# A change to a kernel

A Trainium2 kernel in raw Bass for eight cores. Each change is traced through the code before it is run; then its result is given, and at the end why.

## The inputs

From the reference program:

~~~python
kernel_name = 'mk_conv_seq_d2_conv_nchw512_594d44'
~~~

The reference program's inputs, by name, type and shape, before any split over the cores:

~~~text
x: float32 [8, 512, 32, 32]
L0_conv_w_qkv: float32 [1536, 512]
L0_conv_w_proj: float32 [512, 512]
L0_conv_gamma: float32 [512]
L0_conv_beta: float32 [512]
L1_conv_norm_w: float32 [512]
L1_conv_norm_b: float32 [512]
L1_conv_qkv_w: float32 [1536, 512]
L1_conv_qkv_b: float32 [1536]
L1_conv_proj_w: float32 [512, 512]
L1_conv_proj_b: float32 [512]
~~~

## The kernel

This version passes the check below. Parts that the changes do not touch are left out, as marked.

~~~python
import math
from contextlib import ExitStack
import concourse.bass as bass
import concourse.mybir as mybir
import numpy as np
F32 = mybir.dt.float32
F16 = mybir.dt.float16
ALU = mybir.AluOpType
ACT = mybir.ActivationFunctionType
AX = mybir.AxisListType
CORES = 8
LAYERS = 2
P = 128
HALF = 64
COLS = 512
GROUP = 64
EPS = 1e-5
WEIGHT_SCALE = 16.0
SHIFT_UNIT = 1024.0
HEADROOM = 256.0
SLOTS = 32
QK_FIRST = (3, 1, 1)
OPEN_V_FROM = 2
OPEN_MAX_SLOTS = (0, 4)
B_SLOTS = ((5, 12), (1, 12), (0, 12), (0, 10))
SHIFT_B = (12, 12, 12, 12)
A_SLOTS = ((15, 28), (13, 27), (13, 27))
SHIFT_A = (28, 28, 27)
# ... lines 29 to 35 stand in the diff
OPEN_WEIGHT_MAXIMA = {1: 0, 3: 1, 5: 2, 7: 3}
X_SUM_PAIR = 3
X_SUM_SLOTS = {18: 0, 20: 1, 22: 2, 24: 3}
X_SQUARE_SLOTS = {13: 0, 17: 1, 21: 2, 25: 3}
QKV, PROJ = "qkv", "proj"
# ... lines 41 to 47 left out
def build_program():
    C, N = 512, 1024
    CT = C // P
    PAIRS = CT
    MT = N // P
    NH = N // COLS
    QT = COLS // P
    PW = 3 * P
    ATT = PAIRS * SLOTS
    UNITS = ATT // MT
    RING = 4
    EXP_SCALE = float(HALF) ** -0.5 / WEIGHT_SCALE ** 2
    UNSCALE = 1.0 / WEIGHT_SCALE ** 2
    SHIFT_BONUS = math.log(HEADROOM) / EXP_SCALE / SHIFT_UNIT
    VW, VL = 136, 72
# ... lines 63 to 69 left out
    items = []
    for L in range(LAYERS):
        items += [("v", L, 0, 1)]
        for p in range(PAIRS):
            if p < PAIRS - 1:
                items += [("qk", L, p + 1, k) for k in range(4)]
            else:
                items += [("v", L, p, 1)]
            if p:
# ... lines 79 to 91 stand in the diff
        for part in range(2):
            maxima += [("max", L, 0, 0, nt, mh) for nt in range(part * QT, (part + 1) * QT) for mh in range(2)]
            maxima += [("shift", L, 0, 0, part)]
        for p in range(PAIRS):
# ... lines 96 to 98 left out
    MAX_INDEX = {m: n for n, m in enumerate(maxima)}
    SHIFTS = {m: n for n, m in enumerate(m for m in maxima if m[0] == "shift")}
    def side_slots(p):
        looks = p < PAIRS - 1
        maxes = {t: [] for t in range(SLOTS)}
        first, to = B_SLOTS[p]
# ... lines 105 to 107 left out
        products = {t: [] for t in range(SLOTS)}
        evict = {t: [] for t in range(SLOTS)}
# ... lines 110 to 126 left out
        def deal(its, size, first, last):
            pieces = [(it, k) for it in its for k in range(size)]
            for t, (k0, k1) in spread(len(pieces), first, last).items():
                parts = {}
                for it, k in pieces[k0:k1]:
# ... lines 132 to 144 stand in the diff
        return (it[0], L, *it[1:])
    Q0, Q1, K0, K1 = ("q", 0), ("q", 1), ("k", 0), ("k", 1)
    OPEN_MADE = {it: n for n, it in enumerate([Q0, K0, K1, Q1, "v"])}
    open_acts = [("high", Q0, 0), ("high", K0, 0), ("high", K1, 0), ("high", K0, 1), ("high", K1, 1),
                 ("whole", K0), ("whole", K1), ("high", Q0, 1), ("whole", Q0), ("high", Q1, 0), ("whole", Q1),
# ... lines 150 to 153 left out
    OPEN_REST = {it: n for n, it in enumerate(open_rests)}
    ACTS, LOWS, RESTS = len(open_acts), len(open_lows), len(open_rests)
    WEIGHTS = {(*at, t): (name, k) for at, name, slots in WEIGHT_SETS for k, t in enumerate(slots)}
    in_time = [((QKV, 0, p), k) for p in range(2) for k in range(CT)] + [WEIGHTS[at] for at in sorted(WEIGHTS)]
    W_DONE = {it: n + 1 for n, it in enumerate(in_time)}
    with ExitStack() as ctx:
        def sb(name, shape, dt):
            return ctx.enter_context(nc.sbuf_tensor(name, shape, dt))
        def bank(name):
            return ctx.enter_context(nc.psum_tensor(name, [P, COLS], F32))
        def sem(name):
            return ctx.enter_context(nc.semaphore(name))
# ... lines 166 to 169 left out
        x_f32 = sb("x_f32", [P, CT, N], F32)
        x_hi = sb("x_hi", [P, CT, N], F16)
        x_lo = sb("x_lo", [P, CT, N], F16)
# ... lines 173 to 179 left out
        p_lo = sb("p_lo", [P, 2, MT, COLS], F16)
        h_f32 = xy = p_f32
        assert (RING, 2 * COLS) == (CT, N)
        o_pair = sb("o_pair", [P, MT, P], F32)
        o_hi = sb("o_hi", [P, CT, N], F16)
        o_lo = sb("o_lo", [P, CT, N], F16)
        o_hi_f32, o_lo_f32 = (t[:, :, :].rearrange("p c n -> p (c n)").bitcast(F32) for t in (o_hi, o_lo))
# ... lines 187 to 193 stand in the diff
        params = sb("params", [P, 8 * CT], F32)
        no_bias = sb("no_bias", [P, 1], F32)
        qkv_bias, proj_bias = params[:, 0:3 * CT], params[:, 3 * CT:4 * CT]
        gain = (params[:, 4 * CT:5 * CT], params[:, 6 * CT:7 * CT])
        offset = (params[:, 5 * CT:6 * CT], params[:, 7 * CT:8 * CT])
# ... lines 199 to 207 stand in the diff
        square = [sb(f"square{n}", [P, CT], F32) for n in range(2)]
        var = [sb(f"var{n}", [P, CT], F32) for n in range(2)]
        rstd = [sb(f"rstd{n}", [P, CT], F32) for n in range(2)]
# ... lines 211 to 214 left out
        res_bias = sb("res_bias", [P, CT], F32)
        minus_half = sb("minus_half", [P, CT], F32)
        s_bank = [bank("s_bank0"), bank("s_bank1")]
        m_bank = [bank("m_bank0"), bank("m_bank1")]
        o_bank = [bank("o_bank0"), bank("o_bank1")]
        g_bank = [bank("g_bank0"), bank("g_bank1")]
        open_bank = {Q0: o_bank[0], Q1: o_bank[1], K0: g_bank[0], K1: g_bank[1], "v": s_bank[1]}
        x_loaded = [sem(f"x_loaded{k}") for k in range(CT)]
        w_loaded = [sem(f"w_loaded{k}") for k in range(CT)]
        pair_loaded = [sem(f"pair_loaded{p}") for p in range(1, PAIRS)]
        next_loaded = [sem(f"next_loaded{n}") for n in range(2)]
        proj_loaded, params_loaded = sem("proj_loaded"), sem("params_loaded")
        const_step, const_ready, params_ready = sem("const_step"), sem("const_ready"), sem("params_ready")
# ... lines 228 to 234 stand in the diff
        rows_joined = sem("rows_joined")
        shift_placed = [sem("shift_placed0"), sem("shift_placed1")]
        late_shift_placed = sem("late_shift_placed")
# ... lines 238 to 246 stand in the diff
        rstd_ready = [sem(f"rstd_ready{n}") for n in range(2)]
        norm_ready = sem("norm_ready")
        out_ready, stored = sem("out_ready"), sem("stored")
        block = ctx.enter_context(nc.Block())
        def own(h):
            return slice(h * HALF, (h + 1) * HALF)
        def shift_row(h):
            return HALF if h == 0 else 0
        def half_cols(nh):
            return slice(nh * COLS, (nh + 1) * COLS)
# ... lines 257 to 263 stand in the diff
            return y[:, :, :].rearrange("p a n -> p (a n)")[:, (p - 2) * CT * PW:(p - 1) * CT * PW]\
                .rearrange("p (k n) -> p k n", k=CT)
        def pair_cols(p):
            return slice(p * PW, (p + 1) * PW)
# ... lines 268 to 271 left out
        def bias(L, column, rows=slice(0, P)):
            return qkv_bias[rows, column:column + 1] if L else no_bias[rows, :]
        POOL_RESTS = ATT // 2 - 1
# ... lines 275 to 283 left out
        def _(sp):
# ... lines 285 to 335 left out
            for k in range(CT):
                sp.dma_start(stage(0, 0)[:, k, :], w_qkv[0][k * P:(k + 1) * P, pair_cols(0)]).then_inc(w_loaded[k], 16)
                sp.dma_start(x_f32[:, k, :], x[k * P:(k + 1) * P, :]).then_inc(x_loaded[k], 16)
# ... lines 339 to 341 left out
                    .then_inc(pair_loaded[p - 1], 16)
            load_proj(0, 0)
            open_layer(0)
# ... lines 345 to 352 stand in the diff
        @block.gpsimd
        def _(pool):
            steps = [0]
            def step(ins):
                steps[0] += 1
                ins.then_inc(const_step, 1)
# ... lines 359 to 384 left out
            def open_layer(L):
                for n, it in enumerate(open_rests):
                    what = it if it == "v" else it[0]
                    if n:
                        pool.wait_ge(open_rest, L * RESTS + n)
                    pool.wait_ge(open_act, L * ACTS + max(OPEN_ACT[("whole", what)],
                                                          OPEN_ACT[("high", "v") if it == "v" else ("high", *it)]) + 1)
                    if it == "v":
                        ins = pool.tensor_tensor(v[:, 0, 0:QT, :, VL:VL + HALF],
                                                 open_whole["v"].rearrange("p (m h d) -> p m h d", m=QT, h=2),
                                                 v[:, 0, 0:QT, :, 0:HALF], ALU.subtract)
                    else:
                        (which, nh), h = open_part(what), it[1]
                        upper, lower, rows = ((q_a, q_b, own(h)), (k_a, k_a, own(1 - h)))[which]
                        ins = pool.tensor_tensor(lower[rows, 0, h, half_cols(nh)], open_whole[what][own(h), :],
                                                 upper[own(h), 0, h, half_cols(nh)], ALU.subtract)
                    ins.then_inc(open_rest, 1)
                pool.wait_ge(open_rest, (L + 1) * RESTS)
# ... lines 403 to 420 stand in the diff
            x_rest(2)
            open_layer(1)
            low_parts(1)
        @block.tensor
        def _(pe):
# ... lines 426 to 428 left out
            def v_terms(p, mt):
                rows, terms = slice(mt * P, (mt + 1) * P), []
# ... lines 431 to 434 left out
            def proj_terms(ot, nh, c0, c1):
                cols, terms = half_cols(nh), []
                for c in range(c0, c1):
                    wh, wl = w_hi[:, c, proj_cols(ot)], w_lo[:, c, proj_cols(ot)]
                    terms += [(wh, o_hi[:, c, cols]), (wh, o_lo[:, c, cols]), (wl, o_hi[:, c, cols])]
                return terms
            def claim(item):
                n = INDEX[item]
                if n >= 2:
                    pe.wait_ge(*free(items[n - 2]))
            def products(item, k0=0, k1=None):
                what, L, a, b = item
                g = bank_of(item)
                areas = [g[:, :]]
                if what == "qk":
                    terms = [t for k in range(CT) for t in qkv_terms(a, b // 2, k, half_cols(b % 2))]
# ... lines 451 to 458 stand in the diff
                    claim(item)
                for k in range(k0, k1):
                    last = pe.matmul(areas[k // run], *terms[k], start=(k % run == 0), stop=(k % run == run - 1))
                if k1 == len(terms):
                    last.then_inc(g_made, 1)
            def maximum(item):
                what, L, p, h, *rest = item
                n = MAX_INDEX[item]
                if n >= 2:
                    pe.wait_ge(max_read, n - 1)
                m = m_bank[n % 2]
                if what == "shift":
                    pe.wait_ge(rows_joined, SHIFTS[item] + 1)
# ... lines 472 to 483 stand in the diff
                    last = pe.transpose(g[:, j * P:(j + 1) * P], o_pair[:, half * QT + j, :], ident[:, :])
                last.then_inc(g_made, 1)
            def scores(L, T):
                p, h, nh, mt = T // SLOTS, (T % SLOTS) // (NH * MT), (T // MT) % NH, T % MT
# ... lines 488 to 492 left out
                if G >= 2:
                    pe.wait_ge(p_made, G - 1)
                if T % (NH * MT) == 0:
                    pe.wait_ge(shift_placed[h], 16 * (L * PAIRS + p + 1))
# ... lines 497 to 509 left out
            def weighted_sum(L, u, q):
                p, h, buf = u // 4, (u // 2) % 2, u % 2
                st, o, U = p % 2, o_bank[buf], L * UNITS + u
                if q == 0:
                    pe.wait_ge(p_rest, L * POOL_RESTS + (MT // 2) * (u + 1))
                    if U >= 2:
                        pe.wait_ge(o_read, U - 1)
                    if u == 0:
                        pe.wait_ge(open_rest, L * RESTS + OPEN_REST["v"] + 1)
                    if u % 4 == 0:
                        pe.wait_ge(*free(("v", L, p, 1)))
                c = q * (HALF + 1)
                for mt in range(MT):
                    hi, lo = p_hi[:, buf, mt, q * P:(q + 1) * P], p_lo[:, buf, mt, q * P:(q + 1) * P]
                    pe.matmul(o[:, c:c + HALF + 1], hi, v[:, st, mt, h, 0:HALF + 1], start=(mt == 0), stop=False)
                    pe.matmul(o[:, c:c + HALF], hi, v[:, st, mt, h, VL:VL + HALF], start=False, stop=False)
                    last = pe.matmul(o[:, c:c + HALF + 1], lo, v[:, st, mt, h, 0:HALF + 1], start=False,
                                     stop=(mt == MT - 1))
                if q == QT - 1:
                    last.then_inc(o_made, 1)
            def last_sum(L, mt):
                p, u = PAIRS - 1, UNITS - 1
                st, o, buf, h = p % 2, o_bank[u % 2], u % 2, 1
                if mt == 0:
                    pe.wait_ge(o_read, (L + 1) * UNITS - 2)
                if mt >= MT - 2:
                    pe.wait_ge(p_rest_last, 2 * L + mt - (MT - 2) + 1)
                elif mt % 2 == 0:
                    pe.wait_ge(p_rest, L * POOL_RESTS + (MT // 2) * u + mt // 2 + 1)
                for q in range(QT):
                    c, first, last = q * (HALF + 1), mt == 0 and q == 0, mt == MT - 1 and q == QT - 1
                    hi, lo = p_hi[:, buf, mt, q * P:(q + 1) * P], p_lo[:, buf, mt, q * P:(q + 1) * P]
                    pe.matmul(o[:, c:c + HALF + 1], hi, v[:, st, mt, h, 0:HALF + 1], start=first, stop=False,
                              skip_group_check=True)
                    pe.matmul(o[:, c:c + HALF], hi, v[:, st, mt, h, VL:VL + HALF], start=False, stop=False,
                              skip_group_check=True)
                    ins = pe.matmul(o[:, c:c + HALF + 1], lo, v[:, st, mt, h, 0:HALF + 1], start=False, stop=last,
                                    skip_group_check=True)
                if mt == MT - 1:
                    ins.then_inc(o_made, 1)
            def open_products(L, it, k):
                which, nh = open_part(it)
                terms = qkv_terms(0, which, k, half_cols(nh))
                for n, term in enumerate(terms):
                    last = pe.matmul(open_bank[it][:, :], *term, start=(k == 0 and n == 0),
                                     stop=(k == CT - 1 and n == len(terms) - 1))
                if k == CT - 1:
                    last.then_inc(open_made, 1)
            def open_layer(L):
                for k in range(CT):
                    pe.wait_ge(w_low, W_DONE[(QKV, L, 0), k])
# ... lines 561 to 567 stand in the diff
                if L:
                    pe.wait_ge(p_made, L * ATT)
                terms = [t for j in range(QT) for t in v_terms(0, j)]
                run, done = len(terms) // QT, 0
# ... lines 572 to 594 left out
            def attend(L):
                for p in range(PAIRS):
                    maxes, side, _ = SIDE[p]
                    for t in range(SLOTS):
                        T = p * SLOTS + t
                        scores(L, T)
                        for m in maxes[t]:
# ... lines 602 to 659 stand in the diff
                target, source = weight_parts(name, k, w_hi)
                act.activation(target, source, ACT.Copy, scale=WEIGHT_SCALE).then_inc(w_high, 1)
            def later_weights(name, k):
                if name[0] == PROJ:
# ... lines 664 to 666 left out
                else:
                    act.wait_ge(next_loaded[name[2] % 2], 16 * (name[2] // 2 + 1))
                    act.wait_ge(g_made, INDEX[("v", 0, name[2], 1)] + 1)
                weights_high(name, k)
            def open_layer(L):
                for n, (what, it, *h) in enumerate(open_acts):
# ... lines 673 to 688 left out
                    ins.then_inc(open_act, 1)
                evict(("v", L, 0, 1))
            def evict(item):
                what, L, a, b = item
                act.wait_ge(g_made, INDEX[item] + 1)
                g, cols = bank_of(item), half_cols(b % 2)
                if what == "qk":
                    which, st = b // 2, a % 2
                    for h in range(2):
                        last = act.activation((q_a, k_a)[which][own(h), st, h, cols], g[own(h), :], ACT.Identity,
                                              bias=bias(L, which * CT + a, own(h)))
                    last.then_inc(g_high, 1)
                elif what == "v":
                    act.activation(v[:, a % 2, 4 * b:4 * b + 4, :, 0:HALF],
# ... lines 703 to 713 stand in the diff
                act.wait_ge(s_made, G + 1)
                if T % MT == 0 and U >= 2:
                    act.wait_ge(o_made, U - 1)
                if T % 2 == 0 and j >= RING:
                    act.wait_ge(p_rest, L * POOL_RESTS + j - RING + 1)
                act.activation(p_f32[:, j % RING, half_cols(T % 2)], s[:, :], ACT.Exp, scale=EXP_SCALE)
                act.activation(p_hi[:, u % 2, T % MT, :], s[:, :], ACT.Exp, scale=EXP_SCALE).then_inc(p_made, 1)
            def squares_of_x(k):
                act.activation(y[:, k, :], x_f32[:, k, :], ACT.Square, accum_out=x_sums[:, 1, k:k + 1])\
                    .then_inc(x_squared, 1)
            def attend(L):
                for p in range(PAIRS):
                    evictions = SIDE[p][2]
                    for t in range(SLOTS):
                        for it in evictions[t]:
                            evict(of_layer(L, it))
                        if (L, p, t) in WEIGHTS:
# ... lines 731 to 748 stand in the diff
                act.activation(x_hi[:, k, :], x_f32[:, k, :], ACT.Identity, scale=norm_a[1][:, k:k + 1],
                               bias=norm_b[1][:, k:k + 1]).then_inc(x_high, 1)
            for k in range(CT):
                act.wait_ge(w_loaded[k], 16)
                weights_high((QKV, 0, 0), k)
                act.wait_ge(x_loaded[k], 16)
                act.activation(x_hi[:, k, :], x_f32[:, k, :], ACT.Copy).then_inc(x_high, 1)
            act.wait_ge(const_ready, 1)
# ... lines 757 to 769 stand in the diff
            open_layer(1)
            attend(1)
            close(1)
        @block.vector
        def _(dve):
            def weights_low(name, k):
                high, source = weight_parts(name, k, w_hi)
                target, _ = weight_parts(name, k, w_lo)
                dve.wait_ge(w_high, W_DONE[name, k])
                dve.scalar_tensor_tensor(out=target, in0=source, scalar=WEIGHT_SCALE, in1=high, op0=ALU.mult,
                                         op1=ALU.subtract).then_inc(w_low, 1)
            def qk_low(L, p, which, nh, h, source):
                upper, lower, rows = ((q_a, q_b, own(h)), (k_a, k_a, own(1 - h)))[which]
                c, cols = which * CT + p, half_cols(nh)
# ... lines 784 to 786 left out
            def v_low(p, half, source):
                return dve.tensor_tensor(v[:, p % 2, 4 * half:4 * half + 4, :, VL:VL + HALF],
                                         source[:, :].rearrange("p (m h d) -> p m h d", m=4, h=2),
                                         v[:, p % 2, 4 * half:4 * half + 4, :, 0:HALF], ALU.subtract)
# ... lines 791 to 801 stand in the diff
                        last = qk_low(L, a, b // 2, b % 2, h, g)
                elif what == "v":
                    last = v_low(a, b, g)
                else:
                    last = dve.scalar_tensor_tensor(out=o_lo[:, a, cols], in0=g[:, :], scalar=bias(L, 2 * CT + a),
                                                    in1=o_hi[:, a, cols], op0=ALU.add, op1=ALU.subtract)
                last.then_inc(g_free, 1)
# ... lines 809 to 827 left out
            def divide(L, u):
                h, nh, U, p = (u // 2) % 2, u % 2, L * UNITS + u, u // 4
                dve.wait_ge(o_made, U + 1)
                if u % 4 == 0 and U:
                    dve.wait_ge(g_made, INDEX[("turn", L, p - 1, 1) if p else ("turn", L - 1, PAIRS - 1, 1)] + 1)
                o = o_bank[u % 2][:, 0:QT * (HALF + 1)].rearrange("p (q d) -> p q d", d=HALF + 1)
                dve.reciprocal(recip[:, u % 2, :], o[:, :, HALF]).then_inc(o_recip, 1)
                dve.wait_ge(o_recip, U + 1)
                dve.tensor_tensor(o_pair[:, nh * QT:(nh + 1) * QT, own(h)], o[:, :, 0:HALF],
                                  recip[:, u % 2, :].unsqueeze(2).to_broadcast([P, QT, HALF]), ALU.mult)\
                    .then_inc(o_read, 1)
# ... lines 839 to 851 left out
            def attend(L):
                for p in range(PAIRS):
                    maxes_at, _, evictions = SIDE[p]
                    for t in range(SLOTS):
                        T = p * SLOTS + t
                        if T == OPEN_MAX_SLOTS[1]:
                            join_rows(("shift", L, 0, 0, 1))
                        if t == SHIFT_B[p]:
                            join_rows(("shift", L, p, 1, 0))
                        if p < PAIRS - 1 and t == SHIFT_A[p]:
                            join_rows(("shift", L, p + 1, 0, 0))
                        for m in maxes_at[t]:
# ... lines 864 to 869 stand in the diff
                            k = X_SUM_SLOTS[t]
                            dve.tensor_reduce(x_sums[:, 0, k:k + 1], x_f32[:, k, :], AX.X, ALU.add).then_inc(x_summed, 1)
                        if (L, p, t - 1) in WEIGHTS:
                            weights_low(*WEIGHTS[L, p, t - 1])
            def last_rest(L, T):
                u, j = T // MT, T // 2
# ... lines 876 to 912 stand in the diff
                link(dve.tensor_copy(mean[n][:, :, :], means))
# ... lines 914 to 939 stand in the diff
                link(dve.scalar_tensor_tensor(out=total, in0=off, scalar=float(N), in1=sv, op0=ALU.mult, op1=ALU.add),
                     dve.tensor_tensor(sq, sq, a, ALU.mult),
                     dve.tensor_tensor(res_bias[:, :], off, proj_bias[:, :], ALU.add))
                link(dve.tensor_tensor(cr, total, sv, ALU.add),
                     dve.tensor_tensor(sq, sq, x_sums[:, 1, :], ALU.add))
                link(dve.tensor_tensor(cr, cr, off, ALU.mult))
                dve.tensor_tensor(sums1[:, 1, :], sq, cr, ALU.add).then_inc(sums_ready, 1)
            def residual(ot):
                dve.scalar_tensor_tensor(out=x_f32[:, ot, :], in0=y[:, ot, :], scalar=norm_a[0][:, ot:ot + 1],
                                         in1=x_f32[:, ot, :], op0=ALU.mult, op1=ALU.add).then_inc(x1_made, 1)
# ... lines 950 to 957 left out
            def normalise(ot):
                dve.wait_ge(x1_made, ot + 1)
                dve.tensor_scalar(h_f32[:, ot, :], x_f32[:, ot, :], norm_a[1][:, ot:ot + 1], norm_b[1][:, ot:ot + 1],
                                  ALU.mult, ALU.add).then_inc(h_made, 1)
            def x_rest(k):
                dve.wait_ge(h_made, k + 1)
                dve.wait_ge(x_high, CT + k + 1)
                dve.tensor_tensor(x_lo[:, k, :], h_f32[:, k, :], x_hi[:, k, :], ALU.subtract).then_inc(x_low, 1)
            for k in range(CT):
                weights_low((QKV, 0, 0), k)
                dve.wait_ge(x_high, k + 1)
                dve.tensor_tensor(x_lo[:, k, :], x_f32[:, k, :], x_hi[:, k, :], ALU.subtract).then_inc(x_low, 1)
            dve.wait_ge(const_ready, 1)
            dve.wait_ge(params_loaded, 16)
            dve.tensor_scalar(qkv_bias, qkv_bias, WEIGHT_SCALE, None, ALU.mult).then_inc(params_ready, 1)
# ... lines 973 to 982 stand in the diff
            residual(1)
            factors1()
# ... lines 985 to 990 left out
            normalise(3)
            x_rest(CT - 1)
# ... lines 993 to 1001 stand in the diff
    from concourse.bass_utils import run_bass_kernel_spmd
    x = np.asarray(x)
# ... lines 1004 to 1021 left out
~~~

## The check

Each version is built for the chip and then run in the instruction-level simulator with its race detector on. The run must end, and the outputs must be finite and agree with the reference within bounds. A version can fail by a data race, a semaphore race, a deadlock, NaN or inf, wrong values, a read of memory that it has not written, or a refusal by the build. The simulator fills memory that was never written with NaN and refuses most reads of bytes that still belong to an earlier tile.

## Change 1, to the kernel above

~~~diff
--- before.py
+++ after.py
@@ -29,7 +29,19 @@
 TURN_SLOTS = (None, (14, 16), (13, 15), (10, 11))
 V_SLOTS = ((16, 25), (16, 30), (18, 30))
 LAST_V_SLOTS = (0, 5)
-PART_SLOTS = (13, 28)
+HELD = ((0, 1), (1, 1), (0, 0))
+HELD_SLOTS = (14, 28)
+LATE_SUM_SLOTS = {26: (0,), 27: (1,), 28: (2, 3)}
+LATE_DIVIDE_SLOT, LATE_TURN_SLOT = 29, 30
+PROJ_ORDER = ((0, 0), (1, 0), (3, 0), (2, 0), (0, 1), (1, 1), (2, 1), (3, 1))
+ACT_READS = (("y", 0, 0), ("square", 0, 0), ("y", 1, 0), ("square", 1, 0), ("turn", 1), ("y", 3, 0), ("square", 3, 0),
+             ("y", 2, 0), ("square", 2, 0), ("y", 0, 1), ("square", 0, 1), ("y", 2, 1), ("y", 1, 1), ("y", 3, 1),
+             ("square", 1, 1))
+DVE_READS = (("cross", 0, 0), ("cross", 1, 0), ("turn", 1), ("cross", 3, 0), ("cross", 2, 0), ("cross", 1, 1),
+             ("cross", 0, 1), ("cross", 3, 1), ("cross", 2, 1), ("square", 2, 1), ("square", 3, 1))
+CROSS_FIRST = ((1, 1), (3, 1))
+X1_BIAS_PAIR = 1
+X1_BIAS_SLOTS = {11: 0, 13: 1, 15: 2, 17: 3}
 SUM_SLOTS = {2: 0, 3: 1, 5: 2, 7: 3}
 LAST_SUM_SLOTS = {29: (0,), 30: (1,), 31: (2, 3)}
 OPEN_WEIGHT_ACTS = {8: 0, 9: 1, 10: 2, 12: 3}
@@ -79,13 +91,11 @@
                 items += [("turn", L, p - 1, half) for half in range(NH)]
             if p < PAIRS - 1:
                 items += [("v", L, p + 1, half) for half in range(2 if p < PAIRS - 2 else 1)]
-            if p == PAIRS - 1:
-                items += [("part", L, ot, nh) for ot in range(CT) for nh in range(NH)]
         items += [("turn", L, PAIRS - 1, half) for half in range(NH)]
-        items += [("final", L, ot, nh) for ot in range(CT) for nh in range(NH)]
     INDEX = {item: n for n, item in enumerate(items)}
-    DVE_FREES = {item: n for n, item in enumerate(i for i in items if i[0] != "part")}
-    ACT_FREES = {item: n for n, item in enumerate(i for i in items if i[0] == "part")}
+    PROJ_INDEX = {it: n for n, it in enumerate(PROJ_ORDER)}
+    ACT_READ = {it: n + 1 for n, it in enumerate(i for i in ACT_READS if i[0] != "turn")}
+    DVE_READ = {it: n + 1 for n, it in enumerate(i for i in DVE_READS if i[0] != "turn")}
     HIGHS = {item: n for n, item in enumerate(i for i in items if i[0] in ("qk", "v", "turn"))}
     maxima = []
     for L in range(LAYERS):
@@ -132,13 +142,14 @@
                     parts.setdefault(it, []).append(k)
                 for it, ks in parts.items():
                     products[t].append((it, ks[0], ks[-1] + 1))
-                    if ks[-1] + 1 == size:
+                    if ks[-1] + 1 == size and it[0] != "held":
                         evict[t + 1].append(it)
         if p < PAIRS - 1:
             deal([("v", p + 1, half) for half in range(2 if p < PAIRS - 2 else 1)], 4 * 3 * CT, *V_SLOTS[p])
         if p == PAIRS - 1:
             deal([("v", p, 1)], 4 * 3 * CT, *LAST_V_SLOTS)
-            deal([("part", ot, nh) for ot in range(CT) for nh in range(NH)], 3 * (CT - 1), *PART_SLOTS)
+            for n, (ot, nh) in enumerate(HELD):
+                deal([("held", ot, nh)], 3 * (CT - 1), HELD_SLOTS[0] + 5 * n, HELD_SLOTS[0] + 5 * n + 4)
         return maxes, products, evict
     SIDE = [side_slots(p) for p in range(PAIRS)]
     def of_layer(L, it):
@@ -187,7 +198,6 @@
         open_whole = {it: o_hi_f32[:, n * COLS:(n + 1) * COLS] for n, it in enumerate((Q0, Q1, K0, K1))}
         open_whole["v"] = o_lo_f32[:, 0:COLS]
         y = sb("y", [P, CT, N], F32)
-        squares = p_lo[:, :, :, :].rearrange("p b (t c) n -> p (b t) (c n)", c=N // COLS)
         rows_ident = sb("rows_ident", [P, MT + P], F32)
         row_max, ident, full_rows = rows_ident[:, 0:MT], rows_ident[:, MT:MT + P], rows_ident[:, 0:P]
         group_mean = sb("group_mean", [P, P], F32)
@@ -199,9 +209,10 @@
         maxes = sb("maxes", [P, 2, 2, MT], F32)
         shift_rows = sb("shift_rows", [MT, 3, P], F16)
         recip = sb("recip", [P, 2, QT], F32)
-        sums0 = sb("sums0", [P, 3, CT], F32)
+        sums0 = sb("sums0", [P, NH, 2, CT], F32)
         sums1 = sb("sums1", [P, 2, CT], F32)
         x_sums = sb("x_sums", [P, 2, CT], F32)
+        xy_sums = sb("xy_sums", [P, NH, CT], F32)
         xy_sum = sb("xy_sum", [P, CT], F32)
         y_sum, plain, plain_sq, cross = (sb(name, [P, CT], F32) for name in ("y_sum", "plain", "plain_sq", "cross"))
         mean = [sb(f"mean{n}", [P, 2, CT], F32) for n in range(2)]
@@ -228,7 +239,8 @@
         w_high, w_low, x_high, x_low = sem("w_high"), sem("w_low"), sem("x_high"), sem("x_low")
         x_low_pool = sem("x_low_pool")
         open_made, open_act, open_low, open_rest = sem("open_made"), sem("open_act"), sem("open_low"), sem("open_rest")
-        g_made, g_high, g_free, g_free_act = sem("g_made"), sem("g_high"), sem("g_free"), sem("g_free_act")
+        g_made, g_high, g_free = sem("g_made"), sem("g_high"), sem("g_free")
+        proj_made, act_read, dve_read = sem("proj_made"), sem("act_read"), sem("dve_read")
         q_copied = [sem(f"q_copied{h}") for h in range(2)]
         k_copied = [sem(f"k_copied{h}") for h in range(2)]
         max_made, max_read = sem("max_made"), sem("max_read")
@@ -238,9 +250,8 @@
         s_made, p_made, p_rest, p_rest_last = sem("s_made"), sem("p_made"), sem("p_rest"), sem("p_rest_last")
         o_made, o_recip, o_read = sem("o_made"), sem("o_recip"), sem("o_read")
         links = sem("links")
-        y_made, x1_made, h_made = sem("y_made"), sem("x1_made"), sem("h_made")
-        squared, x_squared, x_summed = sem("squared"), sem("x_squared"), sem("x_summed")
-        xy_made, xy_summed, xy_own = sem("xy_made"), sem("xy_summed"), sem("xy_own")
+        x1_made, h_made, x1_biased = sem("x1_made"), sem("h_made"), sem("x1_biased")
+        x_squared, x_summed = sem("x_squared"), sem("x_summed")
         sums_ready = sem("sums_ready")
         mean_made = [sem(f"mean_made{n}") for n in range(2)]
         var_ready = [sem(f"var_ready{n}") for n in range(2)]
@@ -257,7 +268,12 @@
         def bank_of(item):
             return g_bank[INDEX[item] % 2]
         def free(item):
-            return (g_free_act, ACT_FREES[item] + 1) if item[0] == "part" else (g_free, DVE_FREES[item] + 1)
+            return g_free, INDEX[item] + 1
+        def proj_bank(L, ot, nh):
+            first = INDEX[("turn", L, PAIRS - 1, 1)] % 2
+            if nh:
+                return (m_bank + s_bank)[ot]
+            return g_bank[first] if ot % 2 == 0 else g_bank[1 - first]
         def stage(L, p):
             if L or p < 2:
                 return w_in[:, p % 2, :, :]
@@ -345,8 +361,7 @@
             attend(0)
             open_layer(1)
             attend(1)
-            for n in range(CT * NH):
-                ot, nh = n // NH, n % NH
+            for n, (ot, nh) in enumerate(PROJ_ORDER):
                 sp.wait_ge(out_ready, n + 1)
                 sp.dma_start(out[ot * P:(ot + 1) * P, half_cols(nh)], y[:, ot, half_cols(nh)]).then_inc(stored, 16)
             sp.wait_ge(stored, 16 * CT * NH)
@@ -403,18 +418,12 @@
             def root(n):
                 pool.wait_ge(var_ready[n], 1)
                 pool.tensor_tensor(rstd[n][:, :], var[n][:, :], minus_half[:, :], ALU.pow).then_inc(rstd_ready[n], 1)
-            def x_times_y(ot):
-                pool.wait_ge(y_made, NH * (ot + 1))
-                pool.tensor_tensor(xy[:, ot, :], x_f32[:, ot, :], y[:, ot, :], ALU.mult).then_inc(xy_made, 1)
             def x_rest(k):
                 pool.wait_ge(h_made, k + 1)
                 pool.wait_ge(x_high, CT + k + 1)
                 pool.tensor_tensor(x_lo[:, k, :], h_f32[:, k, :], x_hi[:, k, :], ALU.subtract).then_inc(x_low_pool, 1)
             open_layer(0)
             low_parts(0)
-            pool.wait_ge(p_rest, POOL_RESTS)
-            for ot in range(CT - 1):
-                x_times_y(ot)
             for n in range(2):
                 root(n)
             x_rest(1)
@@ -451,8 +460,6 @@
                 elif what == "v":
                     terms = [t for j in range(4) for t in v_terms(a, 4 * b + j)]
                     areas = [g[:, j * P:(j + 1) * P] for j in range(4)]
-                else:
-                    terms = proj_terms(a, b, *((0, CT - 1) if what == "part" else (CT - 1, CT)))
                 run = len(terms) // len(areas)
                 k1 = len(terms) if k1 is None else k1
                 if k0 == 0:
@@ -472,12 +479,25 @@
                     pe.transpose(m[:, 0:P], full_rows, ident).then_inc(max_made, 1)
                 else:
                     nt, mh = rest
-                    rows = slice(0, P) if p else own(h)
+                    rows = slice(0, P) if p or h else own(h)
                     pe.matmul(m[:, :], q_a[rows, p % 2, h, nt * P:(nt + 1) * P], k_a[rows, p % 2, h, half_cols(mh)],
                               start=True, stop=True).then_inc(max_made, 1)
+            def project(L, ot, nh, k0, k1):
+                o, terms = proj_bank(L, ot, nh), proj_terms(ot, nh, 0, CT)
+                for k in range(k0, k1):
+                    last = pe.matmul(o[:, :], *terms[k], start=(k == 0), stop=(k == len(terms) - 1))
+                if k1 == len(terms):
+                    last.then_inc(proj_made, 1)
+            def proj_read(L, ot, nh):
+                if L:
+                    pe.wait_ge(out_ready, PROJ_INDEX[ot, nh] + 1)
+                else:
+                    pe.wait_ge(act_read, ACT_READ["y", ot, nh])
             def turn(L, p, half):
                 item = ("turn", L, p, half)
                 claim(item)
+                if p == PAIRS - 1 and half == 1:
+                    proj_read(L, 0, 0)
                 pe.wait_ge(o_read, L * UNITS + 4 * p + 3 + half)
                 g = bank_of(item)
                 for j in range(QT):
@@ -561,7 +581,7 @@
                     pe.wait_ge(*x_split(L, k))
                     if k == 0 and L:
                         pe.wait_ge(o_read, L * UNITS)
-                        pe.wait_ge(*free(("final", L - 1, CT - 1, NH - 1)))
+                        pe.wait_ge(*free(("turn", L - 1, PAIRS - 1, 1)))
                     for it in (Q0, K0, K1):
                         open_products(L, it, k)
                 pe.wait_ge(open_act, L * ACTS + OPEN_ACT[("high", K1, 0)] + 1)
@@ -602,58 +622,79 @@
                             if m == ("max", p + 1, 0, 0, 0):
                                 pe.wait_ge(q_copied[0], 16 * (L * PAIRS + p + 2))
                                 pe.wait_ge(*free(("qk", L, p + 1, 2)))
+                            if m == ("max", 0, 1, 0, 0):
+                                pe.wait_ge(open_rest, L * RESTS + OPEN_REST[(K1, 1)] + 1)
+                                pe.wait_ge(q_copied[1], 16 * (L * PAIRS + 1))
                             if m == ("max", p + 1, 0, 0, 1):
                                 pe.wait_ge(*free(("qk", L, p + 1, 3)))
                             maximum(of_layer(L, m))
                         if p and t in TURN_SLOTS[p]:
                             turn(L, p - 1, TURN_SLOTS[p].index(t))
+                        if p == PAIRS - 1 and t == LATE_TURN_SLOT:
+                            turn(L, p, 0)
                         for it, k0, k1 in side[t]:
                             if it == ("qk", 1, 0) and k0 == 0 and L == 0:
                                 pe.wait_ge(const_ready, 2)
                             if it[0] == "qk" and it[2] == 0 and k0 == 0:
                                 pe.wait_ge(w_low, W_DONE[(QKV, L, it[1]), CT - 1])
-                            if it == ("part", 0, 0) and k0 == 0:
-                                pe.wait_ge(w_low, W_DONE[(PROJ, L), CT - 1])
-                                pe.wait_ge(*free(("turn", L, PAIRS - 2, 1)))
+                            if it[0] == "held":
+                                if it[1:] == HELD[0] and k0 == 0:
+                                    pe.wait_ge(w_low, W_DONE[(PROJ, L), CT - 1])
+                                    pe.wait_ge(*free(("turn", L, PAIRS - 2, 1)))
+                                    pe.wait_ge(max_read, MAX_INDEX[("shift", L, PAIRS - 1, 1, 0)] + 1)
+                                project(L, it[1], it[2], k0, k1)
+                                continue
                             products(of_layer(L, it), k0, k1)
-                        if T % MT in SUM_SLOTS and T >= MT:
+                        if T % MT in SUM_SLOTS and MT <= T < ATT - MT:
                             weighted_sum(L, T // MT - 1, SUM_SLOTS[T % MT])
+                        if p == PAIRS - 1:
+                            for q in LATE_SUM_SLOTS.get(t, ()):
+                                weighted_sum(L, UNITS - 2, q)
                         if p == PAIRS - 1:
                             for mt in LAST_SUM_SLOTS.get(t, ()):
                                 last_sum(L, mt)
             def close(L):
-                turn(L, PAIRS - 1, 0)
-                for mt in range(1 + max(LAST_SUM_SLOTS[SLOTS - 1]), MT):
+                part, whole = 3 * (CT - 1), 3 * CT
+                for mt in range(1 + max(LAST_SUM_SLOTS[SLOTS - 1]), MT - 2):
                     last_sum(L, mt)
+                pe.wait_ge(p_made, (L + 1) * ATT - 1)
+                project(L, 2, 1, 0, part)
+                for mt in range(MT - 2, MT):
+                    last_sum(L, mt)
+                pe.wait_ge(*free(("turn", L, PAIRS - 1, 0)))
+                project(L, 0, 0, part, whole)
+                project(L, 1, 0, 0, whole)
                 turn(L, PAIRS - 1, 1)
-            def final(L, ot):
-                for nh in range(NH):
-                    if ot == 0:
-                        pe.wait_ge(*free(("turn", L, PAIRS - 1, nh)))
-                    products(("final", L, ot, nh))
+                pe.wait_ge(p_made, (L + 1) * ATT)
+                project(L, 3, 1, 0, part)
+                proj_read(L, 1, 0)
+                project(L, 3, 0, 0, whole)
+                pe.wait_ge(*free(("turn", L, PAIRS - 1, 1)))
+                project(L, 2, 0, 0, whole)
+                for ot in range(CT):
+                    project(L, ot, 1, part, whole)
             def group_means(n):
                 if n == 0:
-                    pe.wait_ge(squared, CT)
+                    pe.wait_ge(act_read, len(ACT_READ))
+                    pe.wait_ge(dve_read, len(DVE_READ))
                 else:
                     pe.wait_ge(sums_ready, 1)
                 means = m_bank[n][:, 0:2 * CT].rearrange("p (s c) -> p s c", s=2)
-                ins = pe.matmul(means, group_mean[:, :], (sums0, sums1)[n][:, 0:2, :], start=True, stop=bool(n))
                 if n == 0:
-                    ins = pe.matmul(means[:, 0, :], group_mean[:, :], sums0[:, 2, :], start=False, stop=True)
+                    for nh in range(NH):
+                        ins = pe.matmul(means, group_mean[:, :], sums0[:, nh, :, :], start=(nh == 0), stop=(nh == NH - 1))
+                else:
+                    ins = pe.matmul(means, group_mean[:, :], sums1[:, :, :], start=True, stop=True)
                 ins.then_inc(mean_made[n], 1)
             open_layer(0)
             attend(0)
             close(0)
-            for ot in range(CT):
-                final(0, ot)
             pe.wait_ge(max_read, MAX_INDEX[("max", 1, 0, 0, 0, 0)])
             for n in range(2):
                 group_means(n)
             open_layer(1)
             attend(1)
             close(1)
-            for ot in range(CT):
-                final(1, ot)
         @block.scalar
         def _(act):
             def weights_high(name, k):
@@ -703,11 +744,6 @@
                                    g[:, :].rearrange("p (m h d) -> p m h d", m=4, h=2), ACT.Copy).then_inc(g_high, 1)
                 elif what == "turn":
                     act.activation(o_hi[:, a, cols], g[:, :], ACT.Identity, bias=bias(L, 2 * CT + a)).then_inc(g_high, 1)
-                else:
-                    if L == 0:
-                        act.wait_ge(x_squared, a + 1)
-                    act.activation(y[:, a, cols], g[:, :], ACT.Identity, scale=UNSCALE,
-                                   bias=res_bias[:, a:a + 1] if L else no_bias[:, :]).then_inc(g_free_act, 1)
             def exps(L, T):
                 u, j, G = T // MT, T // 2, L * ATT + T
                 U, s = L * UNITS + u, s_bank[T % 2]
@@ -731,18 +767,35 @@
                             later_weights(*WEIGHTS[L, p, t])
                         if L == 0 and p == X_SUM_PAIR and t in X_SQUARE_SLOTS:
                             squares_of_x(X_SQUARE_SLOTS[t])
+                        if L and p == X1_BIAS_PAIR and t in X1_BIAS_SLOTS:
+                            add_bias(X1_BIAS_SLOTS[t])
                         exps(L, p * SLOTS + t)
+            def add_bias(k):
+                act.activation(x_f32[:, k, :], x_f32[:, k, :], ACT.Identity, bias=res_bias[:, k:k + 1])\
+                    .then_inc(x1_biased, 1)
+            def copy_y(ot, nh):
+                act.wait_ge(proj_made, PROJ_INDEX[ot, nh] + 1)
+                act.wait_ge(x_squared, ot + 1)
+                if (ot, nh) in CROSS_FIRST:
+                    act.wait_ge(dve_read, DVE_READ["cross", ot, nh])
+                act.activation(y[:, ot, half_cols(nh)], proj_bank(0, ot, nh)[:, :], ACT.Identity, scale=UNSCALE,
+                               bias=no_bias[:, :], accum_out=sums0[:, nh, 0, ot:ot + 1]).then_inc(act_read, 1)
+            def square_y(ot, nh):
+                act.wait_ge(act_read, ACT_READ["y", ot, nh])
+                act.activation(x_lo[:, ot, half_cols(nh)], y[:, ot, half_cols(nh)], ACT.Square,
+                               accum_out=sums0[:, nh, 1, ot:ot + 1]).then_inc(act_read, 1)
             def close(L):
                 evict(("turn", L, PAIRS - 1, 0))
-                evict(("turn", L, PAIRS - 1, 1))
-            def squares_of_y(ot):
-                act.wait_ge(y_made, NH * (ot + 1))
-                act.activation(squares[:, ot, :], y[:, ot, :], ACT.Square, accum_out=sums0[:, 1, ot:ot + 1])\
-                    .then_inc(squared, 1)
-            def sum_of_xy(ot):
-                act.wait_ge(xy_made, ot + 1)
-                act.activation(squares[:, CT + ot, :], xy[:, ot, :], ACT.Copy, accum_out=xy_sum[:, ot:ot + 1])\
-                    .then_inc(xy_summed, 1)
+                if L:
+                    evict(("turn", L, PAIRS - 1, 1))
+                    return
+                for what, ot, *nh in ACT_READS:
+                    if what == "turn":
+                        evict(("turn", L, PAIRS - 1, 1))
+                    elif what == "y":
+                        copy_y(ot, *nh)
+                    else:
+                        square_y(ot, *nh)
             def x_round(k):
                 act.wait_ge(norm_ready, 1)
                 act.wait_ge(x1_made, k + 1)
@@ -757,13 +810,6 @@
             open_layer(0)
             attend(0)
             close(0)
-            squares_of_y(0)
-            squares_of_y(1)
-            sum_of_xy(0)
-            squares_of_y(2)
-            squares_of_y(3)
-            sum_of_xy(1)
-            sum_of_xy(2)
             for k in range(CT):
                 x_round(k)
             act.wait_ge(params_ready, 1)
@@ -791,11 +837,6 @@
             def evict(item):
                 what, L, a, b = item
                 g, cols = bank_of(item), half_cols(b % 2)
-                if what == "part":
-                    if L:
-                        dve.wait_ge(g_free_act, ACT_FREES[item] + 1)
-                        dve.tensor_tensor(y[:, a, cols], y[:, a, cols], x_f32[:, a, cols], ALU.add).then_inc(y_made, 1)
-                    return
                 dve.wait_ge(g_high, HIGHS[item] + 1)
                 if what == "qk":
                     for h in range(2):
@@ -864,6 +905,8 @@
                             read_maximum(of_layer(L, m))
                         if T % MT == 0 and T >= 2 * MT:
                             divide(L, T // MT - 2)
+                        if p == PAIRS - 1 and t == LATE_DIVIDE_SLOT:
+                            divide(L, UNITS - 2)
                         for it in evictions[t]:
                             evict(of_layer(L, it))
                         if L == 0 and p == X_SUM_PAIR and t in X_SUM_SLOTS:
@@ -876,37 +919,54 @@
                 dve.wait_ge(p_made, L * ATT + T + 1)
                 dve.tensor_tensor(p_lo[:, u % 2, T % MT, :], p_f32[:, j % RING, half_cols(T % 2)],
                                   p_hi[:, u % 2, T % MT, :], ALU.subtract).then_inc(p_rest_last, 1)
+            def square_of_y(ot, nh):
+                dve.wait_ge(act_read, ACT_READ["y", ot, nh])
+                cols = half_cols(nh)
+                dve.scalar_tensor_tensor(out=x_lo[:, ot, cols], in0=y[:, ot, cols], scalar=1.0, in1=y[:, ot, cols], op0=ALU.mult, op1=ALU.mult,
+                                         accum_out=sums0[:, nh, 1, ot:ot + 1])
+                dve.engine_nop().then_inc(dve_read, 1)
+            def x_times_y(ot, nh):
+                cols = half_cols(nh)
+                if (ot, nh) in CROSS_FIRST:
+                    dve.wait_ge(proj_made, PROJ_INDEX[ot, nh] + 1)
+                    source, scale = proj_bank(0, ot, nh)[:, :], UNSCALE
+                else:
+                    dve.wait_ge(act_read, ACT_READ["y", ot, nh])
+                    source, scale = y[:, ot, cols], 1.0
+                dve.scalar_tensor_tensor(out=x_hi[:, ot, cols], in0=source, scalar=scale,
+                                         in1=x_f32[:, ot, cols], op0=ALU.mult, op1=ALU.mult,
+                                         accum_out=xy_sums[:, nh, ot:ot + 1])
+                dve.engine_nop().then_inc(dve_read, 1)
+            def finish(ot, nh):
+                dve.wait_ge(proj_made, CT * NH + PROJ_INDEX[ot, nh] + 1)
+                dve.wait_ge(x1_biased, ot + 1)
+                cols = half_cols(nh)
+                dve.scalar_tensor_tensor(out=y[:, ot, cols], in0=proj_bank(1, ot, nh)[:, :], scalar=UNSCALE,
+                                         in1=x_f32[:, ot, cols], op0=ALU.mult, op1=ALU.add).then_inc(out_ready, 1)
             def close(L):
                 last_rest(L, ATT - 2)
-                divide(L, UNITS - 2)
                 last_rest(L, ATT - 1)
+                evict(("turn", L, PAIRS - 1, 0))
                 divide(L, UNITS - 1)
-                evict(("turn", L, PAIRS - 1, 0))
-                evict(("turn", L, PAIRS - 1, 1))
+                if L:
+                    for n, (ot, nh) in enumerate(PROJ_ORDER):
+                        if n == 2:
+                            evict(("turn", L, PAIRS - 1, 1))
+                        finish(ot, nh)
+                    return
+                for what, ot, *nh in DVE_READS:
+                    if what == "turn":
+                        evict(("turn", L, PAIRS - 1, 1))
+                    elif what == "cross":
+                        x_times_y(ot, *nh)
+                    else:
+                        square_of_y(ot, *nh)
             chain = [0]
             def link(*steps):
                 for ins in steps:
                     ins.then_inc(links, 1)
                 chain[0] += len(steps)
                 dve.wait_ge(links, chain[0])
-            def final(L, ot, nh):
-                item, cols = ("final", L, ot, nh), half_cols(nh)
-                dve.wait_ge(g_made, INDEX[item] + 1)
-                if nh == 0:
-                    dve.wait_ge(g_free_act, ACT_FREES[("part", L, ot, 1)] + 1)
-                    if L:
-                        dve.wait_ge(y_made, CT * NH + NH * (ot + 1))
-                if L == 0:
-                    ins = dve.scalar_tensor_tensor(out=y[:, ot, cols], in0=bank_of(item)[:, :], scalar=UNSCALE,
-                                                   in1=y[:, ot, cols], op0=ALU.mult, op1=ALU.add,
-                                                   accum_out=sums0[:, 2 * nh, ot:ot + 1])
-                    ins.then_inc(g_free, 1)
-                    dve.engine_nop().then_inc(y_made, 1)
-                else:
-                    ins = dve.scalar_tensor_tensor(out=y[:, ot, cols], in0=bank_of(item)[:, :], scalar=UNSCALE,
-                                                   in1=y[:, ot, cols], op0=ALU.mult, op1=ALU.add)
-                    ins.then_inc(out_ready, 1)
-                    dve.engine_nop().then_inc(g_free, 1)
             def variance(n):
                 dve.wait_ge(mean_made[n], 1)
                 means = m_bank[n][:, 0:2 * CT].rearrange("p (s c) -> p s c", s=2)
@@ -914,26 +974,22 @@
                 link(dve.tensor_tensor(square[n][:, :], mean[n][:, 0, :], mean[n][:, 0, :], ALU.mult))
                 dve.scalar_tensor_tensor(out=var[n][:, :], in0=mean[n][:, 1, :], scalar=EPS, in1=square[n][:, :],
                                          op0=ALU.add, op1=ALU.subtract).then_inc(var_ready[n], 1)
-            def sum_of_xy(ot):
-                dve.wait_ge(y_made, NH * (ot + 1))
-                dve.scalar_tensor_tensor(out=squares[:, CT + ot, :], in0=y[:, ot, :], scalar=1.0, in1=x_f32[:, ot, :],
-                                         op0=ALU.mult, op1=ALU.mult, accum_out=xy_sum[:, ot:ot + 1])
-                dve.engine_nop().then_inc(xy_own, 1)
             def factors0():
                 a, off, t = norm_a[0][:, :], norm_b[0][:, :], tmp[0][:, :]
                 ys, sv, sq, cr = y_sum[:, :], plain[:, :], plain_sq[:, :], cross[:, :]
                 total = sums1[:, 0, :]
                 dve.wait_ge(x_squared, CT)
                 dve.wait_ge(x_summed, CT)
-                dve.wait_ge(xy_summed, CT - 1)
-                dve.wait_ge(xy_own, 1)
-                dve.wait_ge(y_made, NH * CT)
+                dve.wait_ge(act_read, len(ACT_READ))
+                dve.wait_ge(dve_read, len(DVE_READ))
+                link(dve.tensor_tensor(ys, sums0[:, 0, 0, :], sums0[:, 1, 0, :], ALU.add),
+                     dve.tensor_tensor(sq, sums0[:, 0, 1, :], sums0[:, 1, 1, :], ALU.add),
+                     dve.tensor_tensor(xy_sum[:, :], xy_sums[:, 0, :], xy_sums[:, 1, :], ALU.add))
                 dve.wait_ge(rstd_ready[0], 1)
-                link(dve.tensor_tensor(a, rstd[0][:, :], gain[0][:, :], ALU.mult),
-                     dve.tensor_tensor(ys, sums0[:, 0, :], sums0[:, 2, :], ALU.add))
+                link(dve.tensor_tensor(a, rstd[0][:, :], gain[0][:, :], ALU.mult))
                 link(dve.tensor_tensor(t, mean[0][:, 0, :], a, ALU.mult),
                      dve.tensor_tensor(sv, ys, a, ALU.mult),
-                     dve.tensor_tensor(sq, sums0[:, 1, :], a, ALU.mult))
+                     dve.tensor_tensor(sq, sq, a, ALU.mult))
                 link(dve.tensor_tensor(off, offset[0][:, :], t, ALU.subtract),
                      dve.tensor_tensor(sv, sv, x_sums[:, 0, :], ALU.add),
                      dve.scalar_tensor_tensor(out=sq, in0=xy_sum[:, :], scalar=2.0, in1=sq, op0=ALU.mult, op1=ALU.add))
@@ -973,10 +1029,7 @@
             open_layer(0)
             attend(0)
             close(0)
-            for n in range(NH * CT):
-                final(0, n // NH, n % NH)
             variance(0)
-            sum_of_xy(CT - 1)
             factors0()
             residual(0)
             variance(1)
@@ -993,9 +1046,6 @@
             open_layer(1)
             attend(1)
             close(1)
-            for ot in range(CT):
-                for nh in range(NH):
-                    final(1, ot, nh)
     return nc
 def kernel(x, L0_conv_w_qkv, L0_conv_w_proj, L0_conv_gamma, L0_conv_beta, L1_conv_norm_w, L1_conv_norm_b,
            L1_conv_qkv_w, L1_conv_qkv_b, L1_conv_proj_w, L1_conv_proj_b):
~~~

### Trace

1. The hunks in order.
 - Constants: `HELD`, late slots, `PROJ_ORDER`, `ACT_READS`, `DVE_READS`, `CROSS_FIRST`, `X1_BIAS_*` replace `PART_SLOTS`.
 - `items` loses "part" and "final"; new index tables appear.
 - `deal` hands out "held" pieces without evictions.
 - `squares` goes; `sums0` becomes [P,2,2,4]; `xy_sums` is added; semaphores are swapped.
 - `free` uses `INDEX`; `proj_bank` maps outputs onto g, m and s banks.
 - SP stores in `PROJ_ORDER`; Pool loses `x_times_y` and one `p_rest` wait.
 - PE: `project`, `proj_read`, wider rows for the pair-0 head-1 maxima, late sums and turn, a new `close` and `group_means`.
 - ACT: `add_bias`, `copy_y`, `square_y`. DVE: `square_of_y`, `x_times_y`, `finish`, `factors0`.

2. Item numbering. A layer now ends with v(3,1), turn(2,0), turn(2,1), turn(3,0), turn(3,1). PE issues them at slots 0–5, 10, 11, 30 and in `close`, which is list order, so `g_made` matches `INDEX`. DVE evicts every item in that order, so `free` returning `g_free, INDEX[item] + 1` counts correctly.

3. Held banks. HELD gives (0,1) on m_bank0 in slots 14–18, (1,1) on m_bank1 in 19–23, (0,0) on `g_bank[first]` in 24–28. Could a maximum still be using an m bank? The first piece waits `max_read` for shift(3,1,0), whose rows DVE joins at slot 12. The PE placement of that shift is in lines left out. The same piece waits for turn(2,1) to be freed, the last item on `g_bank[first]`, and that also covers o_hi/o_lo of c 0..2. turn(3,0) at slot 30 has the other parity, so the open (0,0) group keeps its bank. Each held group has a whole bank, so no other `start` clears its bits.

4. Late sums. u=14 runs at T=122, 123, 124; the loop guard `T < ATT - MT` leaves u=0..13 to the old slots, none doubled. Its p_rest wait is 4*15=60, i.e. T up to 119, already reachable. DVE divides u=14 at slot 29 after o_made 15; PE's turn at slot 30 waits o_read 15. last_sum at slot 29 waits o_read 14, met by divide(13) at T=120. `close` runs mt 4, 5, then 6, 7; nothing is skipped, since slots 29–31 took 0..3. No cycle here.

5. Score banks. project(2,1) writes s_bank0 after p_made 127, so exps of T=126 have ended; project(3,1) writes s_bank1 after 128. These are the last readers of the two banks.

6. PE close in layer 0. `proj_made` rises in the order (0,0), (1,0), (3,0), (2,0), (0,1), (1,1), (2,1), (3,1), the `PROJ_ORDER`. turn(3,1) overwrites `g_bank[first]`: it waits `proj_read` (0,0), act_read 1. (1,0) takes the other g bank after turn(3,0) is freed; (3,0) waits act_read 3; (2,0) waits turn(3,1) freed. Fourth-channel terms of nh=0 follow the wait on turn(3,0), those of nh=1 the wait on turn(3,1).

7. Can the three engines block each other? ACT: turn(3,0), y00, s00, y10, s10, turn(3,1). DVE: turn(3,0), divide(15), cross00, cross10, turn(3,1). PE's turn(3,1) needs act_read 1 and o_read 16; neither needs turn(3,1). Later, y11 waits for cross11, which waits only for proj_made 6 behind cross20; y31 waits for cross31, which waits for proj_made 8 and follows cross01. cross21 waits for y21, which ACT issues before y11. Every wait points backwards.

8. PSUM sharing. The Trainium skill's PSUM page says even two engines reading one bank and quadrant together collide. Only (1,1) and (3,1) are read by both DVE and ACT; `copy_y` waits `dve_read` there. The increment sits on `engine_nop`; the Vector engine page says an `ENGINE_NOP` does reach the engine, and the replaced code released a PSUM bank by such a nop too. Other crosses read y.

9. Reused x_hi and x_lo. Squares go to x_lo, products to x_hi, both F16 as `squares` was. Is PE still reading x? v(3,1) was its last use, slots 0–5; the writers wait `proj_made`, or `act_read` derived from it, and the TensorE page says matmuls complete in program order. The later rewrite by `x_round` waits `norm_ready`, after factors0 saw all 14 act_read and 10 dve_read. ACT and DVE squares cover disjoint (ot, nh).

10. Statistics. y items: 8 of 8. Squares: ACT 00, 10, 30, 20, 01, 11 and DVE 21, 31, eight. Crosses: eight. Thus every column of sums0 and xy_sums is written before `group_means(0)` and factors0. The means matmul accumulates the two halves with start then stop. In factors0, `sq` is summed, linked, multiplied by linked `a`, then 2·xy is added: the former formula. m_bank0 and m_bank1 are overwritten only after both counters are full.

11. y as target. `copy_y` waits `x_squared` ot+1, so the x squares written there have ended. Layer 1's `finish` overwrites y after DVE's own residual reads; ACT's square reads were awaited in factors0.

12. Bias added early. In layer 1 at pair 1, ACT adds res_bias into x_f32. Does DVE's `normalise` still read it? normalise increments h_made, x_rest then x_low, PE waits on the split of every k, and ACT waits on s_made: ordered. res_bias precedes residual and x1_made. `finish` waits `x1_biased` ot+1, and slots 11, 13, 15, 17 give k=0..3. y then equals product·UNSCALE + x + bias, as before.

13. Layer 1 close. turn(3,1) waits out_ready 1, (3,0) waits 2; DVE finishes (0,0) and (1,0) before evicting turn(3,1), and `proj_made` is offset by 8. SP stores by the same order.

14. Wider maxima. Head 1 of pair 0 now contracts 128 rows of q_a and k_a: the high q copy and the low k. Who wrote them? The new waits name `OPEN_REST[(K1, 1)]` and `q_copied[1]` at 16*(L*4+1), consistent with 16*(L*4+p+2) for pair p+1. Pool increments `open_rest` serially, so earlier rests are covered. The list `open_rests` and SP's copy order are left out, so whether (K0,1) precedes (K1,1) there cannot be read. No shift row sits in q_a or k_a by `qk_low`'s layout (`q_b` takes low q), though the shift DMA is unprinted.

15. Removed waits. Pool's `p_rest` wait guarded `x_times_y` into p_f32, which is gone; normalise into p_f32 follows o_made, hence all rests. Opening layer 1 overwrites g, o and s banks after `group_means(0)` saw every projection read. Space changes by some 48 bytes per partition; semaphores fall by two.

16. Weighing. No fault is established in the printed lines. The riskiest new access is the 128-row maximum, closed by the waits on `open_rest` and `q_copied[1]`; next is the shared PSUM read, closed by the `dve_read` wait in `copy_y`. The forecast is a pass, with residual doubt over the opening order left out.

Verdict before the run: it passes the check (chance of passing: 80 in 100).

### Result

The version passed the check. It also gave the right result on a Trainium2 chip.

## Why change 1 passed

A near version failed with a data race:

~~~text
PsumBankConflict: PSUM bank conflict (core 0): Activation READ(g_bank0) and the earlier DVE READ(g_bank0) both use PSUM bank 6, partitions 0-31, and nothing orders them: the earlier instruction is DVE instruction #263 and engine Activation is only synchronized with DVE instructions through #260.
[cut]
~~~

From that version to this one (the hunks that bear on the fault; 4 others are left out):

~~~diff
--- before.py
+++ after.py
@@ -36,8 +36,9 @@
 PROJ_ORDER = ((0, 0), (1, 0), (3, 0), (2, 0), (0, 1), (1, 1), (2, 1), (3, 1))
 ACT_READS = (("y", 0, 0), ("square", 0, 0), ("y", 1, 0), ("square", 1, 0), ("turn", 1), ("y", 3, 0), ("square", 3, 0),
-             ("y", 2, 0), ("square", 2, 0), ("y", 0, 1), ("y", 1, 1), ("square", 0, 1), ("y", 2, 1), ("square", 1, 1),
-             ("y", 3, 1))
-DVE_READS = (("cross", 0, 0), ("cross", 1, 0), ("turn", 1), ("cross", 3, 0), ("cross", 2, 0), ("cross", 0, 1),
-             ("cross", 1, 1), ("cross", 2, 1), ("square", 2, 1), ("cross", 3, 1), ("square", 3, 1))
+             ("y", 2, 0), ("square", 2, 0), ("y", 0, 1), ("square", 0, 1), ("y", 2, 1), ("y", 1, 1), ("y", 3, 1),
+             ("square", 1, 1))
+DVE_READS = (("cross", 0, 0), ("cross", 1, 0), ("turn", 1), ("cross", 3, 0), ("cross", 2, 0), ("cross", 1, 1),
+             ("cross", 0, 1), ("cross", 3, 1), ("cross", 2, 1), ("square", 2, 1), ("square", 3, 1))
+CROSS_FIRST = ((1, 1), (3, 1))
 X1_BIAS_PAIR = 1
 X1_BIAS_SLOTS = {11: 0, 13: 1, 15: 2, 17: 3}
@@ -777,8 +777,11 @@
                 act.wait_ge(proj_made, PROJ_INDEX[ot, nh] + 1)
                 act.wait_ge(x_squared, ot + 1)
-                act.activation(y[:, ot, half_cols(nh)], proj_bank(ot, nh)[:, :], ACT.Identity, scale=UNSCALE,
+                if (ot, nh) in CROSS_FIRST:
+                    act.wait_ge(dve_read, DVE_READ["cross", ot, nh])
+                act.activation(y[:, ot, half_cols(nh)], proj_bank(0, ot, nh)[:, :], ACT.Identity, scale=UNSCALE,
                                bias=no_bias[:, :], accum_out=sums0[:, nh, 0, ot:ot + 1]).then_inc(act_read, 1)
             def square_y(ot, nh):
-                act.activation(x_lo[:, ot, half_cols(nh)], proj_bank(ot, nh)[:, :], ACT.Square, scale=UNSCALE,
+                act.wait_ge(act_read, ACT_READ["y", ot, nh])
+                act.activation(x_lo[:, ot, half_cols(nh)], y[:, ot, half_cols(nh)], ACT.Square,
                                accum_out=sums0[:, nh, 1, ot:ot + 1]).then_inc(act_read, 1)
             def close(L):
@@ -920,12 +923,16 @@
                 dve.wait_ge(act_read, ACT_READ["y", ot, nh])
                 cols = half_cols(nh)
-                dve.scalar_tensor_tensor(out=x_hi[:, ot, cols], in0=proj_bank(ot, nh)[:, :], scalar=UNSCALE,
-                                         in1=y[:, ot, cols], op0=ALU.mult, op1=ALU.mult,
+                dve.scalar_tensor_tensor(out=x_lo[:, ot, cols], in0=y[:, ot, cols], scalar=1.0, in1=y[:, ot, cols], op0=ALU.mult, op1=ALU.mult,
                                          accum_out=sums0[:, nh, 1, ot:ot + 1])
                 dve.engine_nop().then_inc(dve_read, 1)
             def x_times_y(ot, nh):
-                dve.wait_ge(proj_made, PROJ_INDEX[ot, nh] + 1)
                 cols = half_cols(nh)
-                dve.scalar_tensor_tensor(out=x_hi[:, ot, cols], in0=proj_bank(ot, nh)[:, :], scalar=UNSCALE,
+                if (ot, nh) in CROSS_FIRST:
+                    dve.wait_ge(proj_made, PROJ_INDEX[ot, nh] + 1)
+                    source, scale = proj_bank(0, ot, nh)[:, :], UNSCALE
+                else:
+                    dve.wait_ge(act_read, ACT_READ["y", ot, nh])
+                    source, scale = y[:, ot, cols], 1.0
+                dve.scalar_tensor_tensor(out=x_hi[:, ot, cols], in0=source, scalar=scale,
                                          in1=x_f32[:, ot, cols], op0=ALU.mult, op1=ALU.mult,
                                          accum_out=xy_sums[:, nh, ot:ot + 1])
~~~

The likeliest break was two engines reading one projection bank. In `close(0)`, ACT and DVE both consume each product, and a shared `proj_made` count orders each only behind PE.

The version gives six of the eight products one reader: `copy_y` reads PSUM, and squares and crosses read `y` after `act.wait_ge(act_read, ACT_READ["y", ot, nh])` or its DVE twin. For the two in `CROSS_FIRST`, DVE reads first and `act.wait_ge(dve_read, DVE_READ["cross", ot, nh])` holds `copy_y`.

The near version lacked both: `x_times_y` and `copy_y` had only the same `proj_made` count in common and no wait on each other (`copy_y`'s other wait, `x_squared`, is ACT's own count), and `square_y` also read the bank. The message reports that shape: an ACT read of `g_bank0` unordered with DVE read #263, ACT synchronised only through #260. The exact pair is not named. Likely it is the (0,0) or the (2,0) cross against `copy_y` or `square_y`: 27 items per layer put `turn(0,3,1)` at index 26, so by this version's `proj_bank` both products sit in `g_bank0` in layer 0. The near version's `proj_bank` is not printed.

The deciding rule is the skill's PSUM page, with the message agreeing: two engines on one bank and quadrant collide, reads against reads included.

The trace in hindsight. Step 8 decided it. Step 3 stated the parity without counting it: indices 26 and 53 make `first` 0 in layer 0 and 1 in layer 1, so the layer argument in `proj_bank` matters. Steps 3, 12 and 14 leaned on left-out lines: shift placement, `x_split`, and the order of `open_rests` with the q copies. The pass settles those doubts for the simulator; the chip run separately gave the right result.

To carry over. When a change lets ScalarE and VectorE both consume a matmul result, check that each PSUM bank and quadrant has one reader or a wait between the two readers; a shared wait on the matmul orders neither against the other.
